# A change to a kernel

A Trainium2 kernel in raw Bass. Each change is traced through the code before it is run; then its result is given, and at the end why.

## The inputs

From the reference program:

~~~python
kernel_name = 'mk_flamingo_gated_d1_seqx_r2_3cc987'
~~~

The reference program's inputs, by name, type and shape:

~~~text
x: float32 [8, 512, 1024]
ctx_2048: float32 [8, 512, 1024]
g_xattn: float32 [1]
g_ffn: float32 [1]
L0_xattn_time_decay: float32 [1024]
L0_xattn_time_first: float32 [1024]
L0_ffn_w1: float32 [4096, 1024]
L0_ffn_b1: float32 [4096]
L0_ffn_w2: float32 [1024, 4096]
L0_ffn_b2: float32 [1024]
~~~

## The kernel

This version passes the check below. Parts that the changes do not touch are left out, as marked.

~~~python
import concourse.bass as bass
from concourse import mybir
from contextlib import ExitStack
F32 = mybir.dt.float32
BF16 = mybir.dt.bfloat16
F16 = mybir.dt.float16
ALU = mybir.AluOpType
ACT = mybir.ActivationFunctionType
AX = mybir.AxisListType.X
RMAX = bass.bass_isa.ReduceOp.max
class Chain:
    def __init__(self, eng, sem):
        self.eng, self.sem, self.base, self.n = eng, sem, 0, 0
# ... lines 14 to 23 left out
class Lagged(Chain):
    def slot(self):
# ... lines 26 to 35 left out
def flamingo_wkv_ffn(nc, x, ctx, g_xattn, g_ffn, time_decay, time_first, w1, b1, w2, b2, out):
    NB, T, D = x.shape
    I = w1.shape[0]
    P = 128
    NT = T // P
    NC = D // P
# ... lines 42 to 44 left out
    NTB = NB
    G0 = 4
# ... lines 47 to 55 left out
    x2_dram = nc.dram_tensor("x2_spill", (NB, T, D), F32).ap()
    def batch_view(t, b):
        return t[bass.ds(b, 1)].rearrange("o (t p) c -> p (o t) c", p=P)
    with ExitStack() as es:
        def sb(name, shape, dt):
            return es.enter_context(nc.sbuf_tensor(name, shape, dt))
        def sem(name):
            return es.enter_context(nc.semaphore(name))
        XS = NT * D
        A_W = 16384
        E_W = A_W + NB * XS
        arena = sb("arena", [P, E_W + 3072], F32)
        def words(at, n):
            return arena[:, at:at + n]
        def x_at(b):
            return arena[:, bass.ds(A_W + b * XS, XS)].rearrange("p (t c) -> p t c", t=NT)
        V = [words(i * 2048, 2048).rearrange("p (t c) -> p t c", t=NT) for i in range(4)]
        EK = [words(8192 + i * 2048, 2048).rearrange("p (t c) -> p t c", t=NT) for i in range(2)]
        S_W = T + 2
        STATE = words(12288, 2 * S_W).rearrange("p (a s) -> p a s", a=2)
        ND = [words(13320 + i * 1024, 1024).rearrange("p (a s) -> p a s", a=2) for i in range(2)]
        def xqT(tb):
            return arena[:, bass.ds(tb * 2048, 2048)].bitcast(BF16).rearrange("p (c s) -> p c s", c=NC)
        KH = NI // 2
        def form(at, tiles):
            t = words(at, tiles * 1024).bitcast(F16)
            return t.rearrange("p (t i s) -> p t i s", t=tiles, i=KH) if tiles > 1 else t.rearrange("p (i s) -> p i s", i=KH)
        W1F0 = [words(i * D, D) for i in range(G0)]
        W1B0 = [words(8192 + i * 512, 512).bitcast(BF16) for i in range(G0)]
        X = [A_W + b * XS for b in range(NB)]
        ROWS = words(X[6] + 2048, P)
        W2T = words(X[0], 4 * XS).bitcast(F16).rearrange("p (i h) -> p i h", i=NI)
        B11, B12, B21, B22 = (W2T[:, a * KH:(a + 1) * KH, b * 512:(b + 1) * 512] for a in range(2) for b in range(2))
        TF1, TF2, TF4 = (words(i * 4096, 4096).bitcast(F16).rearrange("p (i h) -> p i h", i=KH) for i in range(3))
        TF3 = B12
        HA1 = [form(12288, 2), form(X[5], 2)]
        HA2 = [form(14336, 2), form(X[5] + 2048, 2)]
        HS1 = [form(X[4], 1), form(X[4] + 3072, 1)]
        HS2 = [form(X[4] + 1024, 1), form(X[7] + 2048, 1)]
        HS4 = [form(X[4] + 2048, 1), form(X[7] + 3072, 1)]
        W1F = [words(X[4] + i * D, D) for i in range(2)]
        W1B = [words(X[5] + i * 512, 512).bitcast(BF16) for i in range(2)]
        W1S = [words(a, 512).bitcast(BF16).rearrange("p (c i) -> p c i", c=NC)
               for a in (X[5] + 1024, X[5] + 1536, X[6], X[6] + 512)]
# ... lines 100 to 105 stand in the diff
        SROW = words(X[6] + 2048, D)
        BROW = words(X[6] + 3072, D)
        HST = [words(X[7] + i * GT, GT) for i in range(4)]
        X2B = [words(X[7] + i * D, D) for i in range(2)]
        def h_ramp(tb):
            return arena[:, bass.ds(A_W - 2048 + tb * XS, 2048)].rearrange("p (i s) -> p i s", i=G0)
        w1T0 = words(E_W, 2048).bitcast(BF16).rearrange("p (g c i) -> p g c i", g=G0, c=NC)
        qb = words(E_W + 2048, 1024).bitcast(BF16).rearrange("p (a c) -> p a c", a=2)
        identf = sb("identf", [P, P], F32)
        identb = sb("identb", [P, P], BF16)
        hmax = sb("hmax", [P, G0 * NTB + (NI - G0) * NG + 1], F32)
        nm, ss, lv, rstd, rt, kb = (sb(n, [P, 2 * NT], F32) for n in
                                        ("nm", "ss", "lv", "rstd", "rt", "kb"))
        DVE_TILES, ACT_TILES = range(NT // 2), range(NT // 2, NT)
        bns = sb("bns", [P, NT, 12], F32)
        bnm = sb("bnm", [P, NT, 2], F32)
        NTT = NB * NT
        nm2, ss2, mx2, rs2, tq2, qs, qo = (sb(n, [P, NTT], F32) for n in
                                           ("nm2", "ss2", "mx2", "rs2", "tq2", "qs", "qo"))
        cols = sb("cols", [P, 2 * NC + NI], F32)
        td, tf_, b1c = cols[:, 0:NC], cols[:, NC:2 * NC], cols[:, 2 * NC:2 * NC + NI]
# ... lines 127 to 137 stand in the diff
        def bank_t(k):
            return psum[:, k, :].bitcast(BF16).rearrange("p (c i) -> p c i", c=NC)
        SQ = psum[:, 6:8, :]
        SQ_LAST = (SQ, psum[:, 4:6, :])
        ident_f, ident_ok = sem("ident_f"), sem("ident_ok")
# ... lines 143 to 158 left out
        xn_ready, qb_ready, xq_T, xq_ready = (sem(n) for n in ("xn_ready", "qb_ready", "xq_T", "xq_ready"))
        mm1, gelu, h_max = sem("mm1"), sem("gelu"), sem("h_max")
        h_st = [sem(f"h_st{i}") for i in range(4)]
        w1_ld = [sem(f"w1_ld{i}") for i in range(2)]
# ... lines 163 to 169 stand in the diff
            sem(n) for n in ("hm_ready", "hmr_ready", "h_coef", "srow_ok", "brow_ok"))
        hf_ld = [sem(f"hf_ld{i}") for i in range(4)]
        hf0_ld = [sem(f"hf0_ld{i}") for i in range(4)]
        hn_ready, hn0_dve, hq_ready, mm2 = (sem(n) for n in ("hn_ready", "hn0_dve", "hq_ready", "mm2"))
        hs_ready, w2f_ready = sem("hs_ready"), sem("w2f_ready")
# ... lines 175 to 181 left out
        act_steps, pool_steps, dve_steps = sem("act_steps"), sem("pool_steps"), sem("dve_steps")
        RAMP_GELU = G0 * NTB
        LAST = NB - 1
        EKV_DVE = (2, 3)
# ... lines 186 to 191 stand in the diff
        G_ALL = RAMP_GELU + NG * (NI - G0) + 1
        H_ST_ALL = 2 * 16 * G0 + 16 * (NI - G0)
        H_ST_LAST = 2 * 16 * G0 + 16 * G0 * (LAST_Q - 1)
        def h_part(B, q8):
            return HF0[q8 - 4] if isinstance(B, int) and B == 0 and q8 >= 4 else HF[q8 % 4]
        def h_part_ld(B, q8):
            if isinstance(B, int) and B == 0:
                return (hf0_ld if q8 >= 4 else hf_ld)[q8 % 4], 16
            return hf_ld[q8 % 4], 16 * (2 * B + q8 // 4)
        with nc.Block() as block:
            @block.sync
            def _(sp):
# ... lines 204 to 224 left out
                def store_x2(b, done):
                    sp.wait_ge(x2_ready, NC * (b + 1))
                    sp.dma_start(batch_view(x2_dram, b), x_at(b)).then_inc(done, 16)
# ... lines 228 to 244 left out
                def store_ramp(tb, k):
                    sp.wait_ge(gelu, G0 * (tb + 1))
                    for i in range(G0):
                        sp.dma_start(h_dram[bass.ds(2 * tb, 2), :, i, :].rearrange("t p s -> p t s"),
                                     h_ramp(tb)[:, i, :].rearrange("p (t s) -> p t s", t=2)
                                     ).then_inc(h_st[k], 16)
                def transpose_w1(m, slot, par):
                    sp.wait_ge(w1_b, m + 1)
                    ge(sp, mm1, RAMP_GELU + NG * (m - 3))
                    sp.sem_inc(sp_steps, 1)
                    sp.dma_start_transpose(W1S[slot], W1B[par]).then_inc(w1_tr[par], 16)
                def transpose_w2(u, r, k):
                    sp.wait_ge(w2_b, u + 1)
                    sp.sem_inc(sp_steps, 1)
                    sp.dma_start_transpose(W2T[:, 8 * k:8 * k + 8, bass.ds(r * P, P)], W2B[k % 2]
                                           ).then_inc(w2_tr[k % 2], 16)
                def load_w1(j, slot):
                    sp.wait_ge(w1_b, j - G0 - 1)
                    sp.dma_start(W1F[slot], w1[bass.ds(j * P, P), :]).then_inc(w1_ld[slot], 16)
                def load_w2(r):
                    ge(sp, w2_b, 4 * r)
                    sp.dma_start(W2F, w2[bass.ds(r * P, P), :].rearrange("p (a s) -> p a s", a=2)).then_inc(w2_ld, 16)
# ... lines 267 to 277 left out
                sp.wait_ge(h_st[1], 2 * 16 * G0)
                sp.wait_ge(h_st[2], 2 * 16 * G0)
                sp.wait_ge(h_max, G0 * (NTB - 1))
                load_w2(0)
                def store_h(j, tg, g, slot):
                    sp.wait_ge(gelu, RAMP_GELU + g + 1)
                    sp.dma_start(h_dram[4 * tg:4 * tg + 4, :, bass.ds(j, 1), :].rearrange("t p o s -> p t (o s)"),
                                 HST[slot].rearrange("p (t s) -> p t s", t=4)).then_inc(h_st[slot], 16)
                def turn_dma(q, jj):
                    first = isinstance(q, int)
                    j = G0 * q + jj
                    if first and jj == 0:
                        transpose_w1(2, 2, 0)
                    for tg in range(NG):
                        store_h(j, tg, NG * (j - G0) + tg, tg)
                        if tg == 0:
# ... lines 294 to 308 stand in the diff
                    sp.dma_start(h_part(B, q8), h_dram[bass.ds(B, 1), :, 4 * k:4 * k + 4, :].rearrange("o p i s -> p (o i) s")
                                 ).then_inc(done, 16)
                for jj in range(G0):
                    turn_dma(1, jj)
                sp.wait_ge(h_st[3], 2 * 16 * G0)
                sp.wait_ge(h_max, G0 * NTB)
                sp.dma_start(BROW, b2.rearrange("(a n) -> a n", a=1).to_broadcast([P, D])
# ... lines 316 to 319 left out
                for n, (jj, tg) in enumerate(LAST_ORDER):
                    store_h(G0 * LAST_Q + jj, tg, NG * (NI - 2 * G0) + n + (n == 15), n % 4)
                    if n == 0:
                        transpose_w1(NI - G0 - 1, 3, 1)
# ... lines 324 to 343 stand in the diff
                    sp.wait_ge(hq_ready, (1, 5, 5, 6)[q8] if isinstance(B, int) and B == 1 and q8 < 4 else 8 * B + q8 - 3)
                    load_h_part(B, q8)
                def x2_rows(t, B):
                    return t.rearrange("b s c -> (b s) c")[bass.ds(B * TB2, TB2), :]
                def load_x2(B, tt):
                    if not isinstance(B, int) or B > 0:
# ... lines 350 to 354 left out
                for tt in range(2):
                    sp.wait_ge(h_st[tt], H_ST_ALL)
                    sp.wait_ge(h_max, G_ALL - 4 + tt)
                    load_x2(0, tt)
                for q8 in range(4):
                    load_h(1, q8)
                def block_dma(B, first, last):
                    for tt in range(2):
                        if not first:
                            store_o(B - 1, tt)
                    if not last:
                        load_h(B + 1, 4)
                    if not first:
                        load_x2(B, 0)
                    if not last:
                        load_h(B + 1, 5)
                    if not first:
                        load_x2(B, 1)
                    if not last:
                        load_h(B + 1, 6)
                        load_h(B + 1, 7)
                def next_block(B):
                    for q8 in range(4):
                        load_h(B + 2, q8)
# ... lines 379 to 390 left out
            def _(pool):
# ... lines 392 to 399 left out
                def round_weights(dst, src, inv, done):
                    own(nc.gpsimd.tensor_scalar(src, src, inv, MAGIC, ALU.mult, ALU.add))
                    pool.sem_inc(pool_steps, 1)
                    nc.gpsimd.tensor_scalar(dst, src, 1.0, -MAGIC, ALU.mult, ALU.add).then_inc(done, 1)
                def link(ins):
                    own(ins)
                    pool.sem_inc(pool_steps, 1)
                def x_coefs(b, par):
                    c = slice(NT * par, NT * par + NT)
                    r_, v_, t_ = rstd[:, c], rt[:, c], lv[:, c]
                    pool.wait_ge(x_r0, b + 1)
                    pool.sem_inc(pool_steps, 1)
                    link(nc.gpsimd.tensor_scalar(v_, ss[:, c], 1.0 / D, LNEPS, ALU.mult, ALU.add))
                    link(nc.gpsimd.tensor_tensor(t_, r_, r_, ALU.mult))
                    link(nc.gpsimd.tensor_tensor(t_, t_, v_, ALU.mult))
                    link(nc.gpsimd.tensor_scalar(t_, t_, -0.5, 1.5, ALU.mult, ALU.add))
                    link(nc.gpsimd.tensor_tensor(r_, r_, t_, ALU.mult))
                    link(nc.gpsimd.tensor_tensor(kb[:, c], nm[:, c], r_, ALU.mult))
                    nc.gpsimd.tensor_scalar(kb[:, c], kb[:, c], 1.0, -SHIFT, ALU.mult, ALU.add).then_inc(x_coef, 1)
                POOL_LINKS = 6
                def ekv(b, gen, par, hf, tiles):
                    pool.wait_ge(v_ld[2 * par + hf], 16 * gen)
                    for t in tiles:
                        pool.wait_ge(ek_ready, NC * b + NT * hf + t + 1)
                        v = V[2 * par + hf][:, t, :]
                        nc.gpsimd.tensor_tensor(v, v, EK[hf][:, t, :], ALU.mult).then_inc(ekv_ready, 1)
                def divide(n, s):
                    pool.wait_ge(recip, n + 1)
                    nd = ND[s % 2]
                    nc.gpsimd.tensor_tensor(nd[:, 0, :], nd[:, 0, :], nd[:, 1, :], ALU.mult).then_inc(y_ready, 1)
                def batch(b, gen, gen_next, par, last):
                    for s in range(NC):
                        if s < 2:
                            ekv(b, gen, par, 1, (2 * s, 2 * s + 1))
                        if s == 3 and not last:
                            x_coefs(b + 1, 1 - par)
                        if s in (5, 6) and not last:
                            ekv(b + 1, gen_next, 1 - par, 0, (2 * s - 10, 2 * s - 9))
                        divide(NC * b + s, s)
                        if last and s >= CH:
# ... lines 440 to 442 left out
                            round_weights(W1B0[i], W1F0[i], iw1[:, i:i + 1], w1a_b)
# ... lines 444 to 447 left out
                    own.enter(2 * POOL_LINKS, it)
                    batch(2 * it + 1, it + 1, it + 2, 1, False)
                    batch(2 * it + 2, it + 2, it + 2, 0, False)
                own.leave((NB - 2) // 2)
# ... lines 452 to 467 stand in the diff
                def turn_pool(q, jj):
# ... lines 469 to 479 stand in the diff
                    own.enter(2 * G0, q - 2)
                    for jj in range(G0):
                        turn_pool(q, jj)
# ... lines 483 to 491 stand in the diff
                pool.wait_ge(brow_ok, 1)
                with pool.Fori(0, NB2) as B:
                    for tt in range(2):
                        add_bias(B, tt)
            @block.scalar
            def _(act):
                own = Chain(act, act_own)
                stat = Lagged(act, act_stat)
                def apart():
                    act.sem_inc(act_steps, 1)
                def x_sums(b, gen, par, tiles):
                    act.wait_ge(x_ld[par], 16 * gen)
                    for t in tiles:
                        k = stat.slot()
                        apart()
                        stat.count(nc.scalar.activation(qb[:, k, :], x_at(b)[:, t, :], ACT.Identity, scale=-1.0 / D,
                                                        accum_out=nm[:, NT * par + t:NT * par + t + 1]))
                def x_squares(b, par, tiles):
                    for t in tiles:
                        c = NT * par + t
                        k = stat.slot()
# ... lines 513 to 515 left out
                def x_rsqrt(b, par):
                    c = slice(NT * par, NT * par + NT)
                    if not isinstance(b, int) or b > 0:
                        stat.sync()
                    act.wait_ge(bn_ready, b + 1)
                    own(nc.scalar.activation(lv[:, c], ss[:, c], ACT.Ln, scale=1.0 / D, bias=eps_c))
# ... lines 522 to 530 left out
                def x2_sums(b, tiles):
                    act.wait_ge(x2_ready, NC * (b + 1))
                    for t in tiles:
                        k = stat.slot()
                        apart()
                        stat.count(nc.scalar.activation(qb[:, k, :], x_at(b)[:, t, :], ACT.Identity, scale=-1.0 / D,
# ... lines 537 to 571 left out
                nc.scalar.activation(tg, g2, ACT.Tanh).then_inc(tanh_ok, 1)
# ... lines 573 to 608 left out
                def normalise(k):
                    xt = arena[:, bass.ds(A_W + k * D, D)]
# ... lines 611 to 632 left out
                def last_gelu():
                    for h in range(2):
                        act.wait_ge(mm1, G_ALL - 1 + h)
                        act.wait_ge(h_st[3], H_ST_ALL - 16)
# ... lines 637 to 640 left out
                def group_gelu(j, jj, g, slot, stored):
                    act.wait_ge(mm1, RAMP_GELU + g + 1)
                    act.wait_ge(h_st[slot], 2 * 16 * G0 + 16 * stored)
                    act.wait_ge(h_max, RAMP_GELU + g - 3)
                    apart()
                    nc.scalar.activation(HST[slot].rearrange("p (a s) -> p a s", a=2),
                                         psum[:, 2 * (slot % 2):2 * (slot % 2) + 2, :], ACT.Gelu,
                                         scale=sc1[:, G0 + jj:G0 + jj + 1], bias=b1c[:, bass.ds(j, 1)]).then_inc(gelu, 1)
                with act.Fori(1, NQ - 1) as q:
                    for jj in range(G0):
                        for tg_ in range(NG):
                            j = G0 * q + jj
                            group_gelu(j, jj, NG * (j - G0) + tg_, tg_, j - G0)
                for n, (jj, tg_) in enumerate(LAST_ORDER[:15]):
                    group_gelu(G0 * LAST_Q + jj, jj, NG * (NI - 2 * G0) + n, n % 4, G0 * (LAST_Q - 1) + n // 4)
                    if n == 8:
                        act.wait_ge(sw2_row, 1)
                        nc.scalar.activation(SROW.rearrange("p (a s) -> p a s", a=2), psum[:, 4:6, :], ACT.Copy
                                             ).then_inc(srow_raw, 1)
                last_gelu()
                def scale_h(B, parts):
                    for q8 in parts:
                        act.wait_ge(*h_part_ld(B, q8))
                        nc.scalar.activation(h_part(B, q8), h_part(B, q8), ACT.Identity, scale=ish, bias=magic_c
                                             ).then_inc(hn_ready, 1)
                def seed(B):
                    act.wait_ge(mm2, 7 * B + 1)
                    ge(act, o_ready, 4 * B)
                    nc.scalar.activation(bank(2), bank(0), ACT.Copy).then_inc(seed_ok, 1)
                def copy_e5(B):
                    act.wait_ge(mm2, 3 if isinstance(B, int) and B == 0 else 7 * B + 2)
                    ge(act, c22_ok, B)
                    nc.scalar.activation(E5, bank(1), ACT.Copy).then_inc(e5_ok, 1)
                def copy_u2(B):
                    act.wait_ge(mm2, 4 if isinstance(B, int) and B == 0 else 7 * B + 3)
# ... lines 676 to 684 stand in the diff
                    if more:
                        scale_h(B + 1, (4, 5))
                    copy_u2(B)
                    if more:
# ... lines 689 to 696 left out
            def _(dve):
                own = Lagged(dve, dve_own)
                def scan(n, s):
# ... lines 700 to 703 left out
                    for a in range(2):
                        nc.vector.tensor_tensor_scan(out=STATE[:, a, 1:T + 1], data0=dec[:, s:s + 1].to_broadcast([P, T]),
                                                     data1=kv[:, a, :], initial=0.0, op0=ALU.mult, op1=ALU.add
# ... lines 707 to 709 left out
                    nc.vector.scalar_tensor_tensor(out=ND[s % 2], in0=kv, scalar=eu[:, s:s + 1],
                                                   in1=STATE[:, :, 0:T], op0=ALU.mult, op1=ALU.add
                                                   ).then_inc(nd_ready, 1)
                def residual(b, n, s):
                    dve.wait_ge(y_T, n + 1)
                    xs = x_at(b)[:, :, s * P:(s + 1) * P]
                    nc.vector.scalar_tensor_tensor(out=xs, in0=bank(4 + s % 2).rearrange("p (t c) -> p t c", t=NT),
                                                   scalar=tg[:, 0:1], in1=xs, op0=ALU.mult, op1=ALU.add
                                                   ).then_inc(x2_ready, 1)
                def newton(r, v, t):
                    own(nc.vector.tensor_tensor(t, r, r, ALU.mult))
                    own(nc.vector.tensor_tensor(t, t, v, ALU.mult))
                    own(nc.vector.tensor_scalar(t, t, -0.5, 1.5, ALU.mult, ALU.add))
                    own(nc.vector.tensor_tensor(r, r, t, ALU.mult))
                def bn_half(b, t, a):
                    return nc.vector.bn_stats(bns[:, t, 6 * a:6 * a + 6], x_at(b)[:, t, a * HALF:(a + 1) * HALF])
                def bn_join(tiles):
                    dve.sem_inc(dve_steps, 1)
# ... lines 728 to 755 left out
                def w_scales(am, sw, inv):
                    own(nc.vector.tensor_scalar(sw, am, 1.0 / QMAX, QEPS, ALU.mult, ALU.max))
                    dve.sem_inc(dve_steps, 1)
                    return nc.vector.reciprocal(inv, sw)
                def prep_w1a(i):
                    dve.wait_ge(w1a_ld, 16 * G0)
                    own(nc.vector.tensor_reduce(am1[:, i:i + 1], W1F0[i], axis=AX, op=ALU.max,
                                                apply_absolute_value=True))
                    w_scales(am1[:, i:i + 1], sw1[:, i:i + 1], iw1[:, i:i + 1]).then_inc(w1a_inv, 1)
# ... lines 765 to 791 left out
                nc.vector.memset(magic_c, MAGIC).then_inc(memset_ok, 1)
# ... lines 793 to 818 left out
                for t in range(NT):
                    dve.wait_ge(x2_sq, NT * LAST + t + 1)
                    nc.vector.tensor_reduce(mx2[:, NT * LAST + t:NT * LAST + t + 1], SQ_LAST[t % 2],
                                            axis=mybir.AxisListType.XY, op=ALU.max).then_inc(x2_max, 1)
                nc.vector.tensor_scalar(tq2[:, :], ss2[:, :], 1.0 / D, LNEPS, ALU.mult, ALU.add).then_inc(v2_ready, 1)
# ... lines 824 to 827 left out
                nc.vector.tensor_reduce(amr, qo[:, :], axis=AX, op=ALU.max).then_inc(am_ready, 1)
# ... lines 829 to 837 left out
                nc.vector.tensor_tensor(qo[:, :], nm2[:, :], qs[:, :], ALU.mult).then_inc(q_coef, 1)
                own(nc.vector.tensor_tensor(y2c, y0, ams, ALU.mult))
                own(nc.vector.tensor_scalar(sx, y2c, 1.0 / QMAX, None, ALU.mult))
                nc.vector.tensor_scalar(sc1[:, 0:G0], sw1[:, 0:G0], sx, None, ALU.mult).then_inc(q_coef, 1)
                evict_w1a(1)
                def round_x(k, t):
# ... lines 844 to 846 left out
                    nc.vector.tensor_scalar(qb[:, t % 2, :], tb_x, MAGIC, -MAGIC, ALU.add, ALU.add).then_inc(qb_ready, 1)
# ... lines 848 to 850 left out
                def ramp_max(tb, i):
                    c = G0 * tb + i
                    dve.wait_ge(gelu, c + 1)
                    nc.vector.tensor_reduce(hmax[:, bass.ds(c, 1)], h_ramp(tb)[:, i, :], axis=AX, op=ALU.max,
                                            apply_absolute_value=True).then_inc(h_max, 1)
                def prep_w1(m, slot, k, gen):
                    col = G0 + k
                    dve.wait_ge(w1_ld[slot], 16 * gen)
                    own(nc.vector.tensor_reduce(am1[:, col:col + 1], W1F[slot], axis=AX, op=ALU.max,
                                                apply_absolute_value=True))
                    own(w_scales(am1[:, col:col + 1], sw1[:, col:col + 1], iw1[:, col:col + 1]))
                    nc.vector.tensor_scalar(sc1[:, col:col + 1], sw1[:, col:col + 1], sx, None, ALU.mult).then_inc(w1_inv, 1)
# ... lines 863 to 896 left out
                dve.wait_ge(h_st[0], 2 * 16 * G0)
                ramp(NTB - 2, False)
                W1_LINKS = 3
                def prep_w2(r):
                    dve.wait_ge(w2_ld, 16 * (r + 1))
                    c = bass.ds(r, 1)
                    own(nc.vector.tensor_reduce(am2[:, c], W2F, axis=mybir.AxisListType.XY, op=ALU.max,
                                                apply_absolute_value=True))
                    w_scales_last = w_scales(am2[:, c], sw2[:, c], iw2)
                    w_scales_last.then_inc(w2_inv, 1)
                W2_LINKS = 2
                ramp_max(NTB - 1, 0)
                ramp_max(NTB - 1, 1)
                ramp_max(NTB - 1, 2)
                ramp_max(NTB - 1, 3)
                def group_max(g, slot):
# ... lines 913 to 931 stand in the diff
                    own.enter(G0 * W1_LINKS + W2_LINKS, q - 2)
                    for jj in range(G0):
                        turn_dve(q, jj)
                own.leave(NQ - 3)
                for n in range(NG * G0):
# ... lines 937 to 976 stand in the diff
                own(nc.vector.tensor_scalar(sh, hms, 1.0 / QMAX, QEPS, ALU.mult, ALU.max))
                nc.vector.reciprocal(ish, sh).then_inc(h_coef, 1)
                dve.wait_ge(h_coef, 1)
                own(nc.vector.tensor_tensor(tsh, sh, tg[:, 1:2], ALU.mult))
                def round_h(B, q8, par):
                    k = H_ORDER[q8]
                    if not isinstance(B, int) or B > 0:
                        dve.wait_ge(hn_ready, 8 * B + q8 - 2)
                    else:
                        dve.wait_ge((hn_ready, hn0_dve)[q8 in (1, 3, 5)], 5 if q8 == 7 else q8 // 2 + 1)
                    dst = (HA1, HA2)[k // 4][par][:, :, 4 * (k % 4):4 * (k % 4) + 4, :]
                    nc.vector.tensor_scalar(dst.rearrange("p t i s -> p i t s"),
                                            h_part(B, q8).rearrange("p i (t s) -> p i t s", t=2), -MAGIC, None, ALU.add
                                            ).then_inc(hq_ready, 1)
                def form_s13(B, par, half):
                    c = slice(8 * half, 8 * half + 8)
                    dve.wait_ge(hq_ready, 8 * B + 4 * half + 4)
                    nc.vector.tensor_tensor(HS1[par][:, c, :], HA1[par][:, 1, c, :], HA2[par][:, 1, c, :], ALU.add
                                            ).then_inc(hs_ready, 1)
                    dve.wait_ge(hs_ready, 8 * B + 4 * half + 1)
                    nc.vector.tensor_tensor(HA1[par][:, 1, c, :], HA1[par][:, 0, c, :], HA1[par][:, 1, c, :],
                                            ALU.subtract).then_inc(hs_ready, 1)
                def form_s2(B, par, half):
                    c = slice(8 * half, 8 * half + 8)
                    nc.vector.tensor_tensor(HS2[par][:, c, :], HS1[par][:, c, :], HA1[par][:, 0, c, :], ALU.subtract
                                            ).then_inc(hs_ready, 1)
                def form_s4(B, par, half):
                    c = slice(8 * half, 8 * half + 8)
                    dve.wait_ge(hs_ready, 8 * B + 4 * half + 3)
                    nc.vector.tensor_tensor(HS4[par][:, c, :], HA2[par][:, 0, c, :], HS2[par][:, c, :], ALU.subtract
                                            ).then_inc(hs_ready, 1)
                def by_scale(k, h):
                    own.count(nc.vector.tensor_tensor(bank(k), bank(k), SROW[:, h * 512:(h + 1) * 512], ALU.mult))
                def to_out(B, k, tt, h):
# ... lines 1011 to 1013 left out
                    nc.vector.tensor_tensor(o, bank(k), o, ALU.add).then_inc(o_ready, 1)
                BLOCK_LINKS = 5
                def block_dve(B, par, first, more):
                    nx = 1 - par
                    if not first:
# ... lines 1019 to 1022 left out
                    if not first:
                        to_out(B - 1, 2, 1, 0)
                    if more:
                        for q8 in (1, 2, 3):
                            round_h(B + 1, q8, nx)
# ... lines 1028 to 1031 left out
                    dve.wait_ge(mm2, 2 if first else 7 * B + 4)
# ... lines 1033 to 1038 left out
                    nc.vector.tensor_tensor(bank(3), bank(2), E5, ALU.add).then_inc(c22_ok, 1)
# ... lines 1040 to 1058 left out
                def first_forms():
                    c = [slice(0, 8), slice(8, 16)]
                    for q8 in (0, 2, 4, 6):
                        if q8 < 6:
                            hf = h_part(0, q8 + 1)
                            dve.wait_ge(*h_part_ld(0, q8 + 1))
                            nc.vector.tensor_scalar(hf, hf, ish, MAGIC, ALU.mult, ALU.add).then_inc(hn0_dve, 1)
# ... lines 1066 to 1069 left out
                    for half in range(2):
                        nc.vector.tensor_tensor(HS1[0][:, c[half], :], HA1[0][:, 1, c[half], :], HA2[0][:, 1, c[half], :],
                                                ALU.add).then_inc(hs_ready, 1)
                    dve.wait_ge(hs_ready, 2)
                    for half in range(2):
                        nc.vector.tensor_tensor(HS2[0][:, c[half], :], HS1[0][:, c[half], :], HA1[0][:, 0, c[half], :],
                                                ALU.subtract).then_inc(hs_ready, 1)
                    for half in range(2):
                        nc.vector.tensor_tensor(HA1[0][:, 1, c[half], :], HA1[0][:, 0, c[half], :],
                                                HA1[0][:, 1, c[half], :], ALU.subtract).then_inc(hs_ready, 1)
                    dve.wait_ge(hs_ready, 4)
                    for half in range(2):
                        nc.vector.tensor_tensor(HS4[0][:, c[half], :], HA2[0][:, 0, c[half], :], HS2[0][:, c[half], :],
                                                ALU.subtract).then_inc(hs_ready, 1)
                first_forms()
                dve.wait_ge(srow_raw, 1)
                nc.vector.tensor_scalar(SROW, SROW, tsh, None, ALU.mult).then_inc(srow_ok, 1)
                dve.wait_ge(srow_ok, 1)
                for s_ in h_st[2:]:
                    dve.wait_ge(s_, 2 * 16 * G0 + 16 * (NI - G0))
# ... lines 1090 to 1100 left out
            def _(pe):
                def transposes(dst, src, n, ident):
                    for i in range(n):
                        last = nc.tensor.transpose(dst(i), src(i), ident)
# ... lines 1105 to 1108 left out
                def kv_transpose(b, par, c):
# ... lines 1110 to 1113 left out
                    for a, src in enumerate((V[2 * par + hf], EK[hf])):
                        last = transposes(lambda t: bank(2 * (c % 2) + a)[:, t * P:(t + 1) * P],
                                          lambda t: src[:, t, cc * P:(cc + 1) * P], NT, identf[:, :])
                    last.then_inc(kv_T, 1)
# ... lines 1118 to 1148 left out
                def ramp_product(tb, i):
                    ge(pe, gelu, G0 * (tb - 1) + i + 1)
                    for c in range(NC):
                        last = nc.tensor.matmul(bank(i), w1T0[:, i, c, :], xqT(tb)[:, c, :],
                                                start=(c == 0), stop=(c == NC - 1))
                    last.then_inc(mm1, 1)
# ... lines 1155 to 1169 left out
                def group_product(q, jj, tg_, g, slot):
                    pe.wait_ge(w1_tr[jj % 2], 16 * (2 * (q - 1) + jj // 2 + 1))
                    pe.wait_ge(gelu, RAMP_GELU + g - 1)
                    for c in range(NC):
                        for h in range(2):
                            last = nc.tensor.matmul(bank(2 * (slot % 2) + h), W1S[jj][:, c, :],
                                                    xqT(2 * tg_ + h)[:, c, :], start=(c == 0), stop=(c == NC - 1))
                    last.then_inc(mm1, 1)
                def scale_rows():
                    pe.wait_ge(w2_inv, NC)
                    for c in range(NC):
                        last = nc.tensor.matmul(psum[:, 4 + c // 4, (c % 4) * P:(c % 4 + 1) * P],
                                                sw2[:, c:c + 1].to_broadcast([P, P]), identf[:, :],
                                                start=True, stop=True)
                    last.then_inc(sw2_row, 1)
                with pe.Fori(1, NQ - 1) as q:
                    for jj in range(G0):
                        for tg_ in range(NG):
                            group_product(q, jj, tg_, NG * (G0 * (q - 1) + jj) + tg_, tg_)
                for n, (jj, tg_) in enumerate(LAST_ORDER[:15]):
                    group_product(LAST_Q, jj, tg_, NG * (NI - 2 * G0) + n, n % 4)
# ... lines 1191 to 1193 left out
                for h in range(2):
                    for c in range(NC):
                        last = nc.tensor.matmul(bank(2 + h), W1S[3][:, c, :], xqT(NTB - 2 + h)[:, c, :],
                                                start=(c == 0), stop=(c == NC - 1))
                    last.then_inc(mm1, 1)
                def product(k, lhs, rhs, onto):
                    for i in range(KH):
                        last = nc.tensor.matmul(bank(k), lhs[:, i, :], rhs[:, i, :], start=(i == 0 and not onto),
                                                stop=(i == KH - 1), skip_group_check=onto)
                    last.then_inc(mm2, 1)
                def block_product(B, par):
                    first = isinstance(B, int) and B == 0
                    a11, s3 = HA1[par][:, 0], HA1[par][:, 1]
                    a12, a22 = HA2[par][:, 0], HA2[par][:, 1]
                    def product_c11(lhs, rhs, onto, at):
                        for i in range(KH):
                            if i % 4 == 0:
                                pe.wait_ge(hq_ready, at(i))
                            last = nc.tensor.matmul(bank(0), lhs[:, i, :], rhs[:, i, :], start=(i == 0 and not onto),
                                                    stop=(i == KH - 1), skip_group_check=onto)
                        last.then_inc(mm2, 1)
                    ge(pe, o_ready, 4 * (B - 1) + 1)
                    if first:
                        product_c11(a11, B11, False, lambda i: i // 4 + 1)
                        pe.wait_ge(seed_ok, 1)
                        product_c11(a12, B21, True, lambda i: i // 4 + 5)
                    else:
                        product_c11(a11, B11, False, lambda i: 8 * B + i // 2 + 1)
# ... lines 1222 to 1233 stand in the diff
                        product(0, a12, B21, True)
                    pe.wait_ge(u2_ok, B + 1)
                    if first:
                        pe.wait_ge(hs_ready, 6)
                    product(2, s3, TF3, True)
                    pe.wait_ge(e5_ok, B + 1)
# ... lines 1240 to 1247 stand in the diff
                block_product(0, 0)
                block_product(1, 1)
                with pe.Fori(0, (NB2 - 2) // 2) as it:
                    block_product(2 * it + 2, 0)
# ... lines 1252 to 1254 left out
def kernel(**inputs):
# ... lines 1256 to 1261 left out
    for name in _INS:
        a = _np.ascontiguousarray(inputs[name])
        arrays[f"in_{name}_dram"] = a
        args.append(nc.dram_tensor(f"in_{name}_dram", a.shape, _mybir.dt.from_np(a.dtype), kind="ExternalInput").ap())
    shape = inputs['x'].shape
    args.append(nc.dram_tensor("out_0_dram", shape, _mybir.dt.float32, kind="ExternalOutput").ap())
# ... lines 1268 to 1270 left out
~~~

## The check

Each version is built for the chip and then run in the instruction-level simulator with its race detector on. The run must end, and the outputs must be finite and agree with the reference within bounds. A version can fail by a data race, a semaphore race, a deadlock, NaN or inf, wrong values, a read of memory that it has not written, or a refusal by the build. The simulator fills memory that was never written with NaN and refuses most reads of bytes that still belong to an earlier tile.

## Change 1, to the kernel above

~~~diff
--- before.py
+++ after.py
@@ -100,6 +100,7 @@
         W2F = arena[:, X[4] + 2048:X[4] + 2048 + 2 * XS].rearrange("p (a s) -> p a s", a=2)[:, :, 0:2048]
         HF = [words(a, 1024).rearrange("p (i s) -> p i s", i=4) for a in (E_W, E_W + 1024, E_W + 2048, X[6] + 1024)]
         U2, E5 = words(X[6], 512), words(X[6] + 512, 512)
+        W2G = [words(a, 1024) for a in (E_W, E_W + 1024, E_W + 2048, X[6] + 2048)]
         HF0 = [words(a, 1024).rearrange("p (i s) -> p i s", i=4)
                for a in (X[4] + 2048, X[4] + 3072, X[5] + 2048, X[5] + 3072)]
         W2B = [words(X[6] + 1024 + i * 512, 512).bitcast(F16) for i in range(2)]
@@ -127,11 +128,12 @@
         am1, sw1, iw1, sc1 = (sb(n, [P, 2 * G0], F32) for n in ("am1", "sw1", "iw1", "sc1"))
         am2, sw2 = (sb(n, [P, NC], F32) for n in ("am2", "sw2"))
         dec, eu, lsc, lbi = (sb(n, [P, NC], F32) for n in ("dec", "eu", "lsc", "lbi"))
-        one = sb("one", [P, 24], F32)
+        one = sb("one", [P, 32], F32)
         g2, tg = one[:, 0:2], one[:, 2:4]
         eps_c, magic_c = one[:, 4:5], one[:, 5:6]
         amr, ams, y0, y1, y2c, isx, sx = (one[:, i:i + 1] for i in range(6, 13))
-        hmr, hms, sh, ish, tsh, iw2 = (one[:, i:i + 1] for i in range(13, 19))
+        hmr, hms, sh, ish, tsh, iw2, iw2g, pool_word = (one[:, i:i + 1] for i in range(13, 21))
+        am2g = one[:, 24:28]
         psum = es.enter_context(nc.psum_tensor("psum", [P, 8, 512], F32))
         def bank(k):
             return psum[:, k, :]
@@ -163,7 +165,7 @@
         w1_inv, w1_b = sem("w1_inv"), sem("w1_b")
         w1_tr = [sem(f"w1_tr{i}") for i in range(2)]
         w2_tr = [sem(f"w2_tr{i}") for i in range(2)]
-        w2_ld = sem("w2_ld")
+        w2_ld, w2g_ld = sem("w2_ld"), sem("w2g_ld")
         w2_inv, w2_b = (sem(n) for n in ("w2_inv", "w2_b"))
         sw2_row, srow_raw, brow_ld = sem("sw2_row"), sem("srow_raw"), sem("brow_ld")
         hm_ready, hmr_ready, h_coef, srow_ok, brow_ok = (
@@ -186,6 +188,7 @@
         X2_SUM, X2_SQUARE = (2, 3, 4, 5), (3, 4, 5, 6)
         AHEAD = 2 * NT
         H_ORDER = (0, 4, 1, 5, 2, 6, 3, 7)
+        ROW_G = NC - 1
         LAST_Q = NQ - 1
         LAST_ORDER = ((0, 0), (1, 0), (0, 1), (1, 1), (2, 0), (3, 0), (2, 1), (3, 1),
                       (0, 2), (1, 2), (2, 2), (3, 2), (0, 3), (1, 3), (2, 3), (3, 3))
@@ -294,15 +297,15 @@
                             transpose_w1(G0 * (q - 1) + jj + 3, (jj + 3) % G0, (jj + 1) % 2)
                         if tg == 1:
                             load_w1(j + 4, jj % 2)
-                        if first and tg in (1, 2):
-                            u = 2 * jj + tg - 1
-                            transpose_w2(u, u // 4, u % 4)
-                        if not first and tg == 1:
-                            transpose_w2(G0 * q + jj, q, jj)
-                        if first and tg == 2 and jj == 1:
-                            load_w2(1)
+                        if tg == 1 and jj:
+                            transpose_w2(G0 * (q - 1) + jj - 1, q - 1, jj - 1)
+                        if tg == 1 and jj == 0 and not first:
+                            transpose_w2(G0 * (q - 1) - 1, q - 2, G0 - 1)
+                        if first and tg == 3 and jj == 1:
+                            for k in range(4):
+                                sp.dma_start(W2G[k], w2[ROW_G * P:, k * D:(k + 1) * D]).then_inc(w2g_ld, 16)
                         if tg == 2 and jj == 3:
-                            load_w2(q + 1)
+                            load_w2(q)
                 def load_h_part(B, q8):
                     k = H_ORDER[q8]
                     done = h_part_ld(B, q8)[0]
@@ -324,20 +327,25 @@
                     if n == 1:
                         for s in h_st:
                             sp.wait_ge(s, H_ST_LAST)
+                    if n == 0:
+                        transpose_w2(23, 5, 3)
+                    if n in (2, 3, 4, 5):
+                        transpose_w2(22 + n, ROW_G, n - 2)
+                    if n in (6, 7, 8, 9):
+                        transpose_w2(22 + n, 6, n - 6)
+                    if n == 5:
+                        sp.wait_ge(w2_b, 28)
                         for q8 in range(3):
                             load_h_part(0, q8)
-                    if 3 <= n < 7:
-                        transpose_w2(25 + n, 7, n - 3)
-                    if n == 7:
+                    if n == 9:
+                        for s in h_st[0:2]:
+                            sp.wait_ge(s, H_ST_LAST + 2 * 16)
+                        for q8 in range(4, 8):
+                            load_h_part(0, q8)
+                    if n == 10:
                         for s in w2_tr:
                             sp.wait_ge(s, 16 * 2 * NC)
                         load_h_part(0, 3)
-                        sp.wait_ge(w2_b, 4 * NC)
-                        for q8 in range(4, 7):
-                            load_h_part(0, q8)
-                        for s in h_st[0:2]:
-                            sp.wait_ge(s, H_ST_LAST + 2 * 16)
-                        load_h_part(0, 7)
                 sp.wait_ge(x2_st, 16 * 7)
                 sp.wait_ge(x2_st7, 16)
                 def load_h(B, q8):
@@ -452,16 +460,19 @@
                 batch(LAST, NB // 2, None, 1, True)
                 pool.wait_ge(am_ready, 1)
                 nc.gpsimd.partition_all_reduce(ams, amr, P, RMAX).then_inc(amr_ready, 1)
+                nc.gpsimd.tensor_scalar(pool_word, magic_c, 1.0, 0.0, ALU.mult, ALU.add)
                 def round_w1(m, slot, k, done):
                     pool.wait_ge(w1_inv, m + 1)
                     ge(pool, w1_tr[slot], 16 * done)
                     pool.sem_inc(pool_steps, 1)
                     round_weights(W1B[slot], W1F[slot], iw1[:, G0 + k:G0 + k + 1], w1_b)
-                def round_w2(u, r, slot, k, done):
-                    pool.wait_ge(w2_inv, r + 1)
+                def round_w2(u, inv_at, inv, piece, slot, done):
+                    pool.wait_ge(w2_inv, inv_at)
                     ge(pool, w2_tr[slot], 16 * done)
                     pool.sem_inc(pool_steps, 1)
-                    round_weights(W2B[slot], W2F[:, k // 2, (k % 2) * D:(k % 2 + 1) * D], iw2, w2_b)
+                    round_weights(W2B[slot], piece, inv, w2_b)
+                def w2_piece(k):
+                    return W2F[:, k // 2, (k % 2) * D:(k % 2 + 1) * D]
                 pool.wait_ge(qb_ready, 6 * NT)
                 round_w1(0, 0, 0, 0)
                 round_w1(1, 1, 1, 0)
@@ -469,11 +480,8 @@
                     if isinstance(q, int) and jj == 0:
                         round_w1(2, 0, 2, 1)
                     round_w1(G0 * (q - 1) + jj + 3, (jj + 1) % 2, (jj + 3) % G0, 2 * (q - 1) + (jj + 1) // 2 + 1)
-                    if isinstance(q, int):
-                        for u in (2 * jj, 2 * jj + 1):
-                            round_w2(u, u // 4, u % 2, u % 4, u // 2)
-                    else:
-                        round_w2(G0 * q + jj, q, jj % 2, jj, 2 * q + jj // 2)
+                    inv_at = 1 if isinstance(q, int) else q + 1
+                    round_w2(G0 * (q - 1) + jj, inv_at, iw2, w2_piece(jj), jj % 2, 2 * (q - 1) + jj // 2)
                 for jj in range(G0):
                     turn_pool(1, jj)
                 with pool.Fori(2, NQ - 1) as q:
@@ -483,9 +491,12 @@
                 own.leave(NQ - 3)
                 round_w1(NI - G0 - 1, 1, 3, (NI - G0) // 2 - 1)
                 for k in range(4):
-                    round_w2(28 + k, 7, k % 2, k, 14 + k // 2)
+                    round_w2(24 + k, 2, iw2g, W2G[k], k % 2, 12 + k // 2)
+                for k in range(4):
+                    round_w2(28 + k, NC, iw2, w2_piece(k), k % 2, 14 + k // 2)
                 pool.wait_ge(hm_ready, 1)
                 nc.gpsimd.partition_all_reduce(hms, hmr, P, RMAX).then_inc(hmr_ready, 1)
+                pool.wait_ge(hs_ready, 8)
                 def add_bias(B, tt):
                     pool.wait_ge(x2b_ld[tt], 16 * (B + 1))
                     nc.gpsimd.tensor_tensor(X2B[tt], X2B[tt], BROW, ALU.add).then_inc(x2b_ok, 1)
@@ -676,9 +687,13 @@
                     ge(act, o_ready, 4 * B - 1)
                     nc.scalar.activation(U2, bank(2), ACT.Copy).then_inc(u2_ok, 1)
                 def block_act(B, more):
+                    first = isinstance(B, int) and B == 0
+                    if first:
+                        seed(B)
                     if more:
                         scale_h(B + 1, (0, 1))
-                    seed(B)
+                    if not first:
+                        seed(B)
                     if more:
                         scale_h(B + 1, (2, 3))
                     copy_e5(B)
@@ -913,19 +928,35 @@
                     dve.wait_ge(gelu, RAMP_GELU + g + 1)
                     nc.vector.tensor_reduce(hmax[:, bass.ds(RAMP_GELU + g, 1)], HST[slot], axis=AX, op=ALU.max,
                                             apply_absolute_value=True).then_inc(h_max, 1)
+                def prep_w2g():
+                    dve.wait_ge(w2g_ld, 64)
+                    c = am2[:, ROW_G:ROW_G + 1]
+                    for k in range(4):
+                        last = nc.vector.tensor_reduce(am2g[:, k:k + 1], W2G[k], axis=AX, op=ALU.max,
+                                                       apply_absolute_value=True)
+                    own(last)
+                    dve.sem_inc(dve_steps, 1)
+                    own(nc.vector.tensor_reduce(c, am2g, axis=AX, op=ALU.max))
+                    w_scales(c, sw2[:, ROW_G:ROW_G + 1], iw2g).then_inc(w2_inv, 1)
                 def turn_dve(q, jj):
                     if isinstance(q, int) and jj == 0:
                         prep_w1(2, 0, 2, 2)
                     prep_w1(G0 * (q - 1) + jj + 3, (jj + 1) % 2, (jj + 3) % G0, 2 * (q - 1) + (jj + 1) // 2 + 2)
                     for tg_ in range(NG):
                         group_max(NG * (G0 * (q - 1) + jj) + tg_, tg_)
-                        if tg_ == 0 and isinstance(q, int) and jj % 2 == 0:
-                            prep_w2(jj // 2)
-                        if tg_ == 0 and not isinstance(q, int) and jj == 0:
-                            prep_w2(q)
-                def w2_form(dst, a, b, c):
-                    c = slice(4 * c, 4 * c + 4)
-                    nc.vector.tensor_tensor(dst[:, c, :], a[:, c, :], b[:, c, :], ALU.subtract).then_inc(w2f_ready, 1)
+                        if tg_ == 2 and jj == 0:
+                            prep_w2(q - 1)
+                        if tg_ == 2 and jj == 3 and isinstance(q, int):
+                            prep_w2g()
+                formed = []
+                def w2_form(t, c):
+                    dst, a, b, after = {1: (TF1, B12, B11, None), 2: (TF2, B22, TF1, (1, c)),
+                                        3: (TF3, B22, B12, None), 4: (TF4, B21, TF2, (2, c))}[t]
+                    if after:
+                        dve.wait_ge(w2f_ready, formed.index(after) + 1)
+                    c_ = slice(c * P, (c + 1) * P)
+                    nc.vector.tensor_tensor(dst[:, :, c_], a[:, :, c_], b[:, :, c_], ALU.subtract).then_inc(w2f_ready, 1)
+                    formed.append((t, c))
                 for jj in range(G0):
                     turn_dve(1, jj)
                 with dve.Fori(2, NQ - 1) as q:
@@ -937,40 +968,24 @@
                     if n == 0:
                         prep_w1(NI - G0 - 1, 1, 3, (NI - G0) // 2)
                     if n == 15:
-                        w2_form(TF4, B21, TF2, 3)
                         for h in range(2):
                             dve.wait_ge(gelu, G_ALL - 1 + h)
                             nc.vector.tensor_reduce(hmax[:, G_ALL - 2 + h:G_ALL - 1 + h], HST[3][:, h * 512:(h + 1) * 512],
                                                     axis=AX, op=ALU.max, apply_absolute_value=True).then_inc(h_max, 1)
                         continue
                     group_max(NG * (NI - 2 * G0) + n, n % 4)
-                    if n == 1:
-                        prep_w2(NC - 1)
-                    if n == 3:
+                    if n == 2:
+                        prep_w2(6)
+                    if n == 4:
                         dve.wait_ge(brow_ld, 16)
                         nc.vector.tensor_scalar(BROW, BROW, tg[:, 1:2], None, ALU.mult).then_inc(brow_ok, 1)
-                    if n == 6:
+                    if n in (6, 7, 10):
                         for s_ in w2_tr:
-                            dve.wait_ge(s_, 16 * 2 * NC)
-                    if n in (6, 7):
-                        w2_form(TF1, B12, B11, 2 * n - 12)
-                        w2_form(TF1, B12, B11, 2 * n - 11)
-                    if n in (8, 9):
-                        w2_form(TF3, B22, B12, 2 * n - 16)
-                        w2_form(TF3, B22, B12, 2 * n - 15)
-                    if n == 10:
-                        dve.wait_ge(w2f_ready, 4)
-                    if n in (10, 11):
-                        w2_form(TF2, B22, TF1, n - 10)
-                    if n == 12:
-                        w2_form(TF2, B22, TF1, 2)
-                        w2_form(TF2, B22, TF1, 3)
-                    if n == 13:
-                        dve.wait_ge(w2f_ready, 12)
-                        w2_form(TF4, B21, TF2, 0)
-                        w2_form(TF4, B21, TF2, 1)
-                    if n == 14:
-                        w2_form(TF4, B21, TF2, 2)
+                            dve.wait_ge(s_, 16 * {6: 12, 7: 14, 10: 16}[n])
+                    for t, c in {6: ((1, 0), (1, 1)), 7: ((1, 3), (3, 0)), 8: ((3, 1), (3, 3)), 9: ((2, 0), (2, 1)),
+                                 10: ((2, 3), (1, 2)), 11: ((3, 2), (2, 2)), 12: ((4, 0), (4, 1)), 13: ((4, 3),),
+                                 14: ((4, 2),)}.get(n, ()):
+                        w2_form(t, c)
                 dve.wait_ge(h_max, G_ALL)
                 nc.vector.tensor_reduce(hmr, hmax[:, :], axis=AX, op=ALU.max).then_inc(hm_ready, 1)
                 dve.wait_ge(hmr_ready, 1)
@@ -1222,12 +1237,10 @@
                     ge(pe, o_ready, 4 * (B - 1) + 3)
                     pe.wait_ge(hs_ready, 2 if first else 8 * B + 5)
                     if first:
-                        pe.wait_ge(w2f_ready, 4)
+                        pe.wait_ge(w2f_ready, 16)
                     product(1, HS1[par], TF1, False)
                     pe.wait_ge(seed_ok, B + 1)
                     pe.wait_ge(hs_ready, 4 if first else 8 * B + 7)
-                    if first:
-                        pe.wait_ge(w2f_ready, 12)
                     product(2, HS2[par], TF2, True)
                     if not first:
                         pe.wait_ge(hq_ready, 8 * B + 8)
@@ -1240,8 +1253,6 @@
                     pe.wait_ge(hs_ready, 8 * B + 8)
                     product(1, HS4[par], B22, True)
                     pe.wait_ge(c22_ok, B + 1)
-                    if first:
-                        pe.wait_ge(w2f_ready, 16)
                     product(2, a22, TF4, True)
                 for s_ in w2_tr:
                     pe.wait_ge(s_, 16 * 2 * NC)
~~~

### Trace

1. Hunks in order.
- Layout: adds `W2G`, four 1024-word pieces at E_W, E_W+1024, E_W+2048 and X[6]+2048.
- `one` grows from 24 to 32 words, with new columns `iw2g`, `pool_word` and `am2g`.
- Adds semaphore `w2g_ld` and `ROW_G = 7`.
- SP turns: at most one w2 transpose per turn; W2G loads at (q=1, jj=1, tg=3); `load_w2(q)`.
- SP last group: transposes 23 to 31 and the h-part loads are respaced.
- Pool: a scratch op on `pool_word`, `round_w2` with new arguments, rounds 24..27 from W2G, 28..31 from W2F, and a wait on `hs_ready` 8.
- ACT: `seed` comes first in block 0.
- DVE: `prep_w2g`, prep timing, and `w2_form` by 128 columns.
- PE: the first block waits `w2f_ready` 16 once.

2. Space and columns. The printed uses give NC=8, NI=32, NG=4, NT=4, D=1024, XS=4096, NB=8, NQ=8, A_W=16384, E_W=49152. The arena is 52224 words, or 208896 bytes. The rest in bytes: identities 768, hmax 580, six statistics 192, bns/bnm 224, seven NTT arrays 896, cols 192, am1 group 128, am2/sw2 64, dec group 128, one 128. The total is 212196, against about 212,800 (the Trainium skill's SBUF page puts usable space at about 208 KiB). It fits. `range(13, 21)` gives iw2=18, iw2g=19, pool_word=20, and am2g is 24:28, so none overlap.

3. Do the W2G loads hit live data? E_W held `w1T0` and `qb`; X[6]+2048 is the start of `h_ramp(7)` (A_W−2048+7·4096). The load follows `store_h` at g=7, which waits gelu ≥ RAMP_GELU+8. For g=7 ACT waited `h_st[3]` ≥ 128+16 and `h_max` ≥ RAMP_GELU+4. That covers every ramp maximum and all 2·G0 ramp stores on h_st[3]. The gelu count covers the ramp products that read w1T0. The source `w2[896:, k*D:(k+1)*D]` is [128,1024]. This place closes on those two ACT waits.

4. w2 pipeline, q=1. `prep_w2(0)` gives w2_inv 1 and `prep_w2g` gives 2, after `w2g_ld` 64 = 4·16. Pool rounds u=0..3. u=2 needs w2_tr[0] ≥ 16, which is u=0, transposed at jj=1. u=3 needs u=1, transposed at jj=2. `load_w2(1)` at jj=3, tg=2 waits w2_b 4. In q=2, `prep_w2(1)` waits w2_ld 32 and gives w2_inv 3 = q+1; u=3 is transposed at jj=0. In q=6, units 20, 21, 22 go and `load_w2(6)` waits w2_b 24. Unit 23 goes at n=0. `iw2` is rewritten only after w2_b 4r. DVE links per turn remain 3·4+2, so `own.enter` agrees. No cycle appears.

5. Last group, progress. u=24 needs w2_tr[0] 192 (u=22); u=25 needs u=23 (n=0). u=26 needs u=24 (n=2); u=27 needs u=25 (n=3). u=28..31 need w2_inv 8, from DVE n=2, and transposes issued at n=4..7. SP at n=5 waits w2_b 28, and at n=9 w2_b 32. DVE waits 12, 14 and 16 transposes per semaphore at n=6, 7, 10; the transposes are issued by SP n=0, 5, 9. Each arrives without needing later DVE work. Are these intermediate counts ambiguous? Unit u+2's round waits on unit u's full transpose, so only one DMA per w2_tr semaphore is in flight.

6. h parts. HF[0..2] shares bytes with W2G[0..2]; SP waits `w2_b` 28 before loading them. HF0 lies on W2F; at n=9 the transpose of u=31 waited w2_b 32. HF[3] lies on W2B and is loaded after all transposes. Part k=7 of block 0 needs stores n=0,1,4,5, covered by `H_ST_LAST + 2 * 16` on h_st[0:2]. Those bytes are ordered.

7. W2G[3] is `X[6] + 2048`, and so is `SROW = words(X[6] + 2048, D)`. Pool at u=27 reads and rewrites W2G[3] in `round_weights`. ACT writes SROW at n=8 after `act.wait_ge(sw2_row, 1)`. Is anything ordering them?
- sw2_row comes after `pe.wait_ge(w2_inv, NC)`, met by `prep_w2(6)` at DVE n=2, whose data needed `load_w2(6)` and w2_b 24 only.
- `group_gelu` for n=8 waits h_st[0] at 24+2 stores, so stores n=0 and n=4 are done. On SP, store n=4 follows `transpose_w2(25, ...)` of n=3, giving w2_b 26. `transpose_w2(26)` comes after store n=4, and `transpose_w2(27)` and the w2_b 28 wait come after store n=5.
- Its `h_max` wait (g−3) reaches the maximum of n=4. The DVE wait on 14 transposes stands at n=7, too late.

So ACT knows of units 24 and 25 only.

8. Might PE supply the order? The three lines around the `scale_rows` call are left out. PE products wait on w1_tr and gelu; gelu through n=8 depends on stores through n=4. The first store behind w2_b 28 is n=6, which gates gelu n=10, and that follows the SROW write on ACT's own queue. A wait there on n=10 would block ACT itself. Pool's printed outward signal for u=27 is w2_b, and the printed waits on w2_b are all on SP. The order is missing in the reverse direction too, since Pool does not wait on srow_raw.

9. w2_form. (1,0),(1,1) need rows 0,4,1,5: 12 counts. (1,3),(3,0) at n=7 need row 7 and row 4: 14. (1,2) needs row 6: 16 at n=10. TF3 overwrites B12 column c only after TF1 column c. The schedule has 16 forms, matching PE's wait. TF1 covers xqT 0,1 (last used n=5), TF2 xqT 2,3 (n=7), TF4 xqT 4,5 (n=11), and their first writes come at n=6, 9, 12. All closed.

10. Remaining. `seed(0)` first needs mm2 1, which depends on block 0 parts only, and hn_ready keeps its order. `hs_ready` 8 comes from `first_forms` (four pairs). Pool's scratch op is one SBUF input, legal.

11. The forecast rests on steps 7 and 8: Pool's in-place rounding of W2G[3] and ACT's SROW write touch the same 1024 words with no ordering edge in the printed lines. Counts, space and progress otherwise hold, so a data race is expected first. Overwritten weights or scales would be its value-level consequence. The remaining doubt is an edge in an unprinted line.

Verdict before the run: it fails with a data race (chance of passing: 15 in 100).

### Result

The version failed with a data race.

~~~text
RaceCondition: Single-core race (core 0)
WRITE(arena) without proper synchronization with prior op READ(arena) which is Pool instruction #315, but this WRITE is only synchronized with Pool instructions through #311.
Prior Instruction I-1451 :  PL TensorScalarPtr out=[dt.float16@arena_set+84992:[[104448, 128], [1, 1024]]] in=[dt.float32@arena_set+43008:[[52224, 128], [1, 1024]], 1, -12582912] op0=AluOpType.mult reverse0=False op1=AluOpType.add reverse1=False apply_transpose=False is_tensor_scalar_addr=False is_scalar_tensor_tensor=False is_tensor_tensor_scan=False negate_second_output=False  update:S[w2_b]++1
Current Instruction I-2657 : ACT Activation wait:S[sw2_row]>=1 out=[dt.float32@arena_set+43008:[[52224, 128], [1, 1024]]] in=[dt.float32@psum_set+2048:[[4096, 128], [1, 1024]], 0, 1, 0] func=ActivationFunctionType.Copy  update:S[srow_raw]++1
~~~

## Trying a fix

Step 7 found this fault. Prior Pool instruction #315 (I-1451) reads `W2G[3]` at +43008; its `w2_b` output is half-buffer 1, so unit 27. Current ACT I-2657 writes `SROW` there, knowing Pool only through #311. A repair owes ACT a wait on the twenty-eighth `w2_b`; relocating words is needless.

~~~diff
--- before.py
+++ after.py
@@ -666,4 +666,5 @@
                     group_gelu(G0 * LAST_Q + jj, jj, NG * (NI - 2 * G0) + n, n % 4, G0 * (LAST_Q - 1) + n // 4)
                     if n == 8:
+                        act.wait_ge(w2_b, 28)
                         act.wait_ge(sw2_row, 1)
                         nc.scalar.activation(SROW.rearrange("p (a s) -> p a s", a=2), psum[:, 4:6, :], ACT.Copy
~~~

The increment that brings `w2_b` to 28 is attached to the racing read, so the `SROW` write then follows it. Unit 27 needs the transpose of unit 25, which SP issues after store n=3; ACT has already issued gelu 8, so no cycle forms. Later `w2_b` increments come from the same Pool queue, as with SP's waits. The other doubt is a fault that the early stop hid. Chance of passing: 82 in 100.

The patched version passed the check.

The run confirms that no cycle forms, and the check found no further fault behind the race; the patched version was not run on a chip. The patch cures the fault. ACT's `SROW` copy now follows Pool's rounding of unit 27, the only unit rounded in these words. The cause's "its `w2_b` output is half-buffer 1, so unit 27" is false: `w2_b` is the semaphore, and the half-buffer `W2B[1]` serves every odd unit. Reading `W2G[3]` singles out unit 27.

## Why change 1 failed

The rule comes from the message, that a WRITE needs synchronization with the prior READ, and from the Trainium skill's overview: engines run in parallel and synchronize only through semaphores. Before the change, by the printed lines, these words last held `h_ramp(7)`, and ACT's earlier `h_st[3]` and `h_max` waits covered its readers. A chip is exposed too: a late Pool would round the w2 scales in `SROW` as weights and overwrite `SROW`. No run on a chip is shown.

The trace in hindsight. The forecast was right. Step 7 decided it, with the address match and "ACT knows of units 24 and 25 only". Step 8 rested partly on left-out lines around the `scale_rows` call and said so. The message settles that doubt, since no unseen edge carried unit 27's read to ACT. The reverse direction in step 8, Pool not waiting on `srow_raw`, needs no wait of its own once ACT waits for `w2_b` 28. The patched version's pass bears out steps 2, 4, 5 and 9 on space, progress and the `w2_form` order.

To carry over. When a change places a new buffer over words that another name already uses, find the next writer under every old name and check that its waits, directly or through other engines, reach the last use of the new buffer. A wait that guarded the old contents may say nothing about the new user.
